# A change to a kernel

A Trainium2 kernel in Tile. Each change is traced through the code before it is run; then its result is given, and at the end why.

## The inputs

From the reference program:

~~~python
kernel_name = 'mk_prb_d2_jaxref_r4_c920f0'
~~~

The reference program's inputs, by name, type and shape:

~~~text
L0_attn_x: float32 [8, 512, 256]
L0_attn_W_in: float32 [1024, 256]
L0_attn_conv_w: float32 [512, 1, 4]
L0_attn_conv_b: float32 [512]
L0_attn_W_xproj: float32 [48, 512]
L0_attn_W_dt: float32 [512, 16]
L0_attn_b_dt: float32 [512]
L0_attn_A_log: float32 [512, 16]
L0_attn_D_param: float32 [512]
L0_attn_W_out: float32 [256, 512]
L0_ffn_w_gate: float32 [704, 256]
L0_ffn_w_up: float32 [704, 256]
L0_ffn_w_down: float32 [256, 704]
L1_attn_w_qkv: float32 [768, 256]
L1_attn_b_qkv: float32 [768]
L1_attn_w_out: float32 [256, 256]
L1_attn_b_out: float32 [256]
L1_ffn_wqkv: float32 [2, 256, 1536]
L1_ffn_q_scale: float32 [2, 64]
L1_ffn_k_scale: float32 [2, 64]
L1_ffn_wo: float32 [2, 512, 256]
L1_ffn_ln_g: float32 [2, 256]
L1_ffn_ln_b: float32 [2, 256]
L1_ffn_w1: float32 [2, 256, 1364]
L1_ffn_b1: float32 [2, 1364]
L1_ffn_w2: float32 [2, 682, 256]
L1_ffn_b2: float32 [2, 256]
~~~

## The kernel

This version passes the check below. Parts that the changes do not touch are left out, as marked.

~~~python
from contextlib import ExitStack
from itertools import chain
import concourse.bass as bass
import concourse.tile as tile
from concourse import mybir
from concourse.masks import make_identity
from concourse._compat import with_exitstack
FP = mybir.dt.float32
BF = mybir.dt.bfloat16
AF = mybir.ActivationFunctionType
ALU = mybir.AluOpType
AX = mybir.AxisListType
PSUM = bass.MemoryType.PSUM
DRAM = bass.MemoryType.DRAM
P = 128
NB, L, D = 8, 512, 256
NT = L // P
KC = D // P
DI, NS, DR = 512, 16, 16
NC = DI // P
FI = 704
FB = 88
QB = 16
NI = (FI + P - 1) // P
NH, HD, HP = 16, 16, 32
LH, LD = 8, 64
IN = LH * LD
DEPTH = 2
HID = 682
NHC = (HID + P - 1) // P
# ... lines 31 to 36 stand in the diff
    pe, dve, act, pool, sp = nc.tensor, nc.vector, nc.scalar, nc.gpsimd, nc.sync
    flip = [0]
    def evac(dst, src):
        flip[0] ^= 1
        if flip[0]:
# ... lines 42 to 89 stand in the diff
            while at * steps < (i + 1) * others:
                at += 1
                next(other, None)
        for _ in other:
            pass
    def alone(strand):
        for _ in strand:
            pass
    const = ctx.enter_context(tc.tile_pool(name="const", bufs=1))
    dram = ctx.enter_context(tc.tile_pool(name="dram", bufs=2, space=DRAM))
    ident = const.tile([P, P], FP, name="ident")
    make_identity(nc, ident)
    eps_t = const.tile([P, 1], FP, name="eps_t")
    pool.memset(eps_t, EPS)
    def load(p, src, shape, name, eng=sp):
        t = p.tile(shape, FP, name=name)
        eng.dma_start(t, src)
        return t
    def chunks(w):
        return w.rearrange("(k p) n -> p k n", p=P)
    x1_d = [dram.tile([P, NT, D], FP, tag=f"x1_{b}", bufs=1, name=f"x1_{b}") for b in range(NB)]
    with ExitStack() as s0:
        w0 = s0.enter_context(tc.tile_pool(name="w0", bufs=1))
        w1 = s0.enter_context(tc.tile_pool(name="io0", bufs=2))
        sm = s0.enter_context(tc.tile_pool(name="sm0", bufs=3))
# ... lines 115 to 128 stand in the diff
        w_xp = load(w0, chunks(a["w_xp"]), [P, NC, P], "w_xp")
        w_dt = w0.tile([RD + DR, DI], FP, name="w_dt")
        sp.dma_start(w_dt[RD:, :], a["w_dt"])
        b_dt = load(w0, a["b_dt"], [P, NC], "b_dt")
# ... lines 133 to 360 stand in the diff
        sm = s1.enter_context(tc.tile_pool(name="sm1", bufs=4, reuse_waits="tile"))
        one = s1.enter_context(tc.tile_pool(name="one1", bufs=1, reuse_waits="tile"))
        rot = s1.enter_context(tc.tile_pool(name="rot1", bufs=2, reuse_waits="tile"))
        pmm = s1.enter_context(tc.tile_pool(name="pmm1", bufs=6, space=PSUM, reuse_waits="tile"))
        po = s1.enter_context(tc.tile_pool(name="po1", bufs=2, space=PSUM, reuse_waits="tile"))
        def load_x1(b):
            t = w1.tile([P, NT, D], FP, tag="x1", name=f"x1s_{b}")
            sp.dma_start(t, x1_d[b])
            return t
        x1_first = load_x1(0)
        wq = load(w0, chunks(a["wq"]), [P, KC, D], "wq")
        wk = load(w0, chunks(a["wk"]), [P, KC, D], "wk")
        wv = load(w0, chunks(a["wv"]), [P, KC, D], "wv")
        bq = load(w0, a["bq"], [P, 4], "bq")
        bk = load(w0, a["bk"], [P, 4], "bk")
        even = load(w0, a["even"], [P, 2], "even")
        evenq = w0.tile([P, 2], FP, name="evenq")
        dve.tensor_scalar(evenq, even, 0.25, None, ALU.mult)
        dve.tensor_scalar(bq, bq, 0.25, None, ALU.mult)
        bv = load(w0, a["bv"].unsqueeze(0).to_broadcast([P, D]), [P, D], "bv")
        wao = load(w0, chunks(a["wao"]), [P, KC, D], "wao")
        bsum = load(w0, a["bao"].unsqueeze(0).to_broadcast([P, D]), [P, D], "bsum")
        b2l = rot.tile([P, L], FP, tag="rv", bufs=1, name="b2l")[:, :D]
        sp.dma_start(b2l, a["b2"][DEPTH - 1].unsqueeze(0).to_broadcast([P, D]))
        pool.tensor_tensor(bsum, bsum, b2l, ALU.add)
        nms = [w0.tile([P, 2, P], FP, name=f"nm{i}") for i in range(NT)]
        for nm in nms:
            pool.memset(nm, 0.0)
        identb = w0.tile([P, P], BF, name="identb")
        dve.tensor_copy(identb, ident)
        ones = w0.tile([P, P], FP, name="ones")
        pool.memset(ones, 1.0 / D)
        bv_t = w0.tile([P, NT, NH, HP], FP, name="bv_t")
        pool.memset(bv_t, 0.0)
        pool.memset(bv_t[:, :, :, HD : HD + 1], 1.0)
        raw = rot.tile([P, L], FP, tag="rv", bufs=1, name="raw_mask")[:, : 2 * P]
        raw = raw.rearrange("p (m n) -> p m n", n=P)
        sp.dma_start(raw, a["mask"].rearrange("m p n -> p m n"))
        msk = [w0.tile([P, 4, P], BF, name=f"mask{w}") for w in range(2)]
        for j in range(4):
            dve.tensor_copy(msk[0][:, j, :], raw[:, 1, :])
            dve.tensor_copy(msk[1][:, j, :], raw[:, j % 2, :])
        shapes = {
            "wqkv": [P, KC, 3 * IN], "tab": [P, 4, NT, LD], "wo": [P, IN // P, D],
            "wf1": [P, KC, 2 * HID], "wf2": [P, NHC, D],
        }
        lng, lnb, b1, b2c = [], [], [], []
        for l in range(DEPTH):
            lng.append(load(w0, a["lng"][l], [P, KC], f"lng{l}"))
            lnb.append(load(w0, a["lnb"][l], [P, KC], f"lnb{l}"))
            b1.append(load(w0, a["b1"][l], [P, 2, NHC], f"b1{l}"))
            b2c.append(load(w0, a["b2c"][l], [P, KC], f"b2c{l}"))
        held = {}
        def fetch(b, l, *tags):
            for tag in tags if b < NB else ():
                src = tab_d[l] if tag == "tab" else chunks(a[tag][l])
                held[tag] = one.tile(shapes[tag], FP, tag=tag, name=tag)
                sp.dma_start(held[tag], src)
        S0 = 8
        def stream(name, tag="s"):
            s = w1.tile([P, KC, L + S0], FP, tag=tag, name=name)
            pool.memset(s[:, 1, S0 - 1 : S0], 0.0)
            return s
        def shifted(s, k, t0=0, n=L):
            at = S0 + t0 - (k == 1)
            return s[:, k, at : at + n]
        def inv_sqrt(dst, src, bias=0.0):
            act.activation(dst, src, AF.Ln, bias=bias)
            act.activation(dst, dst, AF.Exp, scale=-0.5)
        def rows(g):
            return slice(g * HP, (g + 1) * HP)
        def both(x, j):
            return x.rearrange("p (j n) -> p j n", n=P)[:, 0 : j + 1 : j, :]
# ... lines 434 to 436 left out
        def proj(b):
            x1 = x1s[b] = load_x1(b) if b else x1_first
            xn = one.tile([P, NT, D], FP, tag="hn", name="xn")
            st = sm.tile([P, NT, 6], FP, tag="ln_st", bufs=2, name="ln_st")
            mv = sm.tile([P, NT, 2], FP, tag="ln_mv", bufs=2, name="ln_mv")
            rs = sm.tile([P, NT], FP, tag="ln_rs", bufs=2, name="ln_rs")
            for t in range(NT):
                dve.bn_stats(st[:, t, :], x1[:, t, :])
                dve.bn_aggr(mv[:, t, :], st[:, t, :])
            inv_sqrt(rs, mv[:, :, 1], eps_t)
            for t in range(NT):
                dve.tensor_scalar(
                    xn[:, t, :], x1[:, t, :], mv[:, t, 0:1], rs[:, t : t + 1], ALU.subtract, ALU.mult
                )
            yield
            s = ss_[b] = stream("s0", "s0")
            to_channels(xn, s[:, :, S0:], pmm, "mm")
            yield
            qt = one.tile([P, 4, L], FP, tag="bqt", name="qt")
            kt = one.tile([P, 4, L], FP, tag="bkt", name="kt")
            bs[b] = qt, kt
            for dst, wt, bias, sc in ((qt, wq, bq, evenq), (kt, wk, bk, even)):
                for j in range(KC):
                    ps = pmm.tile([P, L], FP, tag="mm", name="ps_qk")
# ... lines 461 to 465 left out
                    for e in range(2):
                        c = 2 * j + e
                        dve.tensor_scalar(
                            dst[:, c, :], ps, sc[:, e : e + 1], bias[:, c : c + 1], ALU.mult, ALU.add
                        )
                    yield
            for t in range(0, NT, 2):
                ps = pmm.tile([P, L], FP, tag="mm", name="ps_v")
# ... lines 474 to 479 left out
                for i in range(2):
                    dve.tensor_tensor(
                        bv_t[:, t + i, :, :HD], ps[:, i * D : (i + 1) * D].rearrange("p (h d) -> p h d", d=HD),
                        bv.rearrange("p (h d) -> p h d", d=HD), ALU.add,
                    )
                yield
        def smax(b, p):
            qt, kt = bs[b][:2]
            cs = (2 * p, 2 * p + 1)
            back = []
            def to_rows(w):
                pt = pmm.tile([P, L], FP, tag="mm", name="pt_nm")
                for i in range(2):
                    pe.transpose(pt[:, i * P : (i + 1) * P], nms[w][:, i, :], ident)
                qw = qt[:, cs[0] : cs[0] + 2, w * P : (w + 1) * P]
                dve.tensor_tensor(qw, qw, pt[:, : 2 * P].rearrange("p (c n) -> p c n", n=P), ALU.add)
            for w, part in ((1, cs), (2, cs), (3, cs), (0, cs[:1]), (0, cs[1:])):
                banks = [pmm.tile([P, L], FP, tag="mm", name="ps_s") for g in range(4)]
                for i, c in enumerate(part):
                    for g in range(4):
# ... lines 500 to 503 left out
                        else:
                            pe.matmul(halves(banks[g], i), q_, both(k_, w), start=True, stop=True)
                for g in range(4):
                    at = [i * P + g * HP + (1 - i) * HD for i in range(2)]
                    nm = nms[w].rearrange("p i n -> p (i n)")
                    if w == 0:
                        i = part[0] % 2
                        dve.tensor_reduce(nm[:, at[i] : at[i] + 1], banks[g], AX.X, ALU.max, negate=True)
                    else:
                        dve.tensor_reduce(
                            nm[:, at[0] : at[1] + 1 : at[1] - at[0]], banks[g].rearrange("p (i n) -> p i n", i=2),
                            AX.X, ALU.max, negate=True,
                        )
                if back:
                    to_rows(back.pop())
                if part != cs[:1]:
                    back.append(w)
                yield
            to_rows(0)
            yield
        def st(b, p):
            qt, kt = bs[b][:2]
            if p == 0:
                bs[b] += (one.tile([P, 4, L], FP, tag="bot", name="ot"),)
            ot = bs[b][2]
            late = []
            def values(c, js, pts, o):
                for i, j in enumerate(js):
                    for g in range(4):
                        h = 4 * c + g
                        v_ = bv_t[:, j, h, :]
                        dst = o[rows(g), :]
                        if j == 0:
                            pe.matmul(dst, v_, pts[g], start=True, stop=False)
                        else:
                            pe.matmul(both(dst, j), v_, halves(pts[g], i), start=False, stop=(j == NT - 1))
                if js[-1] == NT - 1:
                    evac(ot[:, c, :], o)
            for c in (2 * p, 2 * p + 1):
                for js in ((0,), (1, 2), (3,)):
                    banks = [pmm.tile([P, L], FP, tag="mm", name="ps_st") for g in range(4)]
                    n = L if js == (0,) else 2 * P * len(js)
                    for i, j in enumerate(js):
                        for g in range(4):
# ... lines 548 to 551 left out
                            else:
                                pe.matmul(halves(banks[g], i), k_, both(q_, j), start=True, stop=True)
                    pts = []
                    for g in range(4):
                        pt = rot.tile([P, L], FP, tag="pr", bufs=12, name="pt_e")
                        act.activation(pt[:, :n], banks[g][:, :n], AF.Exp)
# ... lines 558 to 566 left out
        def outer(b):
            ot, x1 = bs.pop(b)[2], x1s[b]
            for t in range(NT):
                ps = pmm.tile([P, L], FP, tag="mm", name="pt_o")
# ... lines 571 to 573 left out
                rs = sm.tile([P, NH], FP, tag="rs", name="rs")
                dve.reciprocal(rs, ph[:, :, HD])
                on = rot.tile([P, D], FP, tag="on", bufs=1, name="on")
# ... lines 577 to 581 left out
                ps = pmm.tile([P, L], FP, tag="mm", name="pt_on")
# ... lines 583 to 587 left out
                ps = pmm.tile([P, L], FP, tag="mm", name="ps_ao")
# ... lines 589 to 594 left out
        def qkv(b, l):
            tc.keep_in_program_order(act.preload_act_table_set("natural_log_exp_and_others"))
            s = ss_.pop(b)
            wqkv, tab = held["wqkv"], held["tab"]
# ... lines 599 to 602 left out
            hd = LD // 2
# ... lines 604 to 606 left out
                    pt = pmm.tile([P, L], FP, tag="mm", name="pt_qk")
# ... lines 608 to 615 left out
                    ps = pmm.tile([P, L], FP, tag="mm", name="ps_qkv")
# ... lines 617 to 628 left out
                    sq, r2 = (rot.tile([P, LH, LD], FP, tag="ht", bufs=6, name=n) for n in ("sq", "r2"))
# ... lines 630 to 646 left out
        def attn(b):
# ... lines 648 to 650 left out
            def scores(w, p):
# ... lines 652 to 655 left out
                    ps = pmm.tile([P, L], FP, tag="mm", name="ps_ls")
# ... lines 657 to 670 left out
                for r in range(2):
                    nm = sm.tile([P, 2], FP, tag="nm", name="nm")
                    rs = sm.tile([P, 2], FP, tag="lrs", bufs=6, name="lrs")
# ... lines 674 to 677 left out
                    for i in range(2):
                        at = slice(i * nk, (i + 1) * nk)
# ... lines 680 to 685 left out
            def scaled(w, p, keys, prs):
                nk = len(keys) * P
                for pr, rs in prs:
                    dve.reciprocal(rs, rs)
                    for i in range(2):
                        at = slice(i * nk, (i + 1) * nk)
                        dve.tensor_scalar(pr[:, at], pr[:, at], rs[:, i : i + 1], None, ALU.mult)
                return w, p, keys, prs
            def turn(w, p, keys, prs):
                prts = []
                for pr, rs in prs:
                    pt = pmm.tile([P, L], FP, tag="mm", name="pt")
                    n = 2 * len(keys) * P
                    for j in range(2 * len(keys)):
                        pe.transpose(pt[:, j * P : (j + 1) * P], pr[:, j * P : (j + 1) * P], ident)
                    prt = rot.tile([P, L], FP, tag="pr", bufs=12, name="prt")
                    evac(prt[:, :n], pt[:, :n])
                    prts.append(prt)
                return w, p, keys, prts
# ... lines 705 to 721 left out
            stages = [scores, scaled, turn, values]
            units = [(w, p) for w in range(NT) for p in range(2)]
            at = [None] * len(stages)
            for i in range(len(units) + len(stages) - 1):
                at = [units[i] if i < len(units) else None] + at[:-1]
# ... lines 727 to 730 left out
        def ffn(b, l):
# ... lines 732 to 735 left out
                ps = pmm.tile([P, L], FP, tag="mm", name="ps_wo")
# ... lines 737 to 745 left out
            pm = pmm.tile([P, L], FP, tag="mm", name="ps_mu")
# ... lines 747 to 751 left out
            pv = pmm.tile([P, L], FP, tag="mm", name="ps_var")
# ... lines 753 to 765 left out
            ht = []
            for c in range(NHC):
                m = min(P, HID - c * P)
                pa = pmm.tile([P, L], FP, tag="mm", name="ps_a")
                pg = pmm.tile([P, L], FP, tag="mm", name="ps_g")
# ... lines 771 to 777 left out
                ht.append(rot.tile([P, L], FP, tag="ht", bufs=6, name="ht"))
# ... lines 779 to 787 left out
                    ps = pmm.tile([P, L], FP, tag="mm", name="ps_w2")
# ... lines 789 to 801 left out
            for t in range(NT):
                cols = slice(t * P, (t + 1) * P)
                ps = pmm.tile([P, L], FP, tag="mm", name="ps_y")
# ... lines 805 to 820 left out
        for b in range(NB):
            more = b + 1 < NB
# ... lines 823 to 828 left out
def kernel(**inputs):
# ... lines 830 to 834 left out
    def cols(x):
# ... lines 836 to 848 left out
    half = np.arange(0, LD, 2, dtype=f)
# ... lines 850 to 853 left out
    scale = np.tile(base[None, :] ** ((tok - L // 2) / f(P // 2))[:, None], 2)
# ... lines 855 to 862 left out
    for at in PIECES:
# ... lines 864 to 914 left out
~~~

## The check

Each version is built for the chip and then run in the instruction-level simulator with its race detector on. The run must end, and the outputs must be finite and agree with the reference within bounds. A version can fail by a data race, a semaphore race, a deadlock, NaN or inf, wrong values, a read of memory that it has not written, or a refusal by the build. The simulator fills memory that was never written with NaN and refuses most reads of bytes that still belong to an earlier tile. Tile gives a tile its slot at its first write; tiles of one tag take their slots in the order in which the code first writes them, while other ready work may be reordered; a deadlock over slots is found when the kernel is built. The race detector takes semaphore waits and drains, with what follows from them, as order. Queue order serves between TensorE's matmuls and transposes, except in the row-tile case below; on another engine it does not order a compute instruction's write after an earlier compute instruction's read, whatever the distance. It also counts as data races, when nothing orders them, two engines on one PSUM bank and 32-partition quadrant, reads included; two matmuls from different row tiles of one tiling mode into one bank and quadrant; and two Pool instructions in which different Q7 cores both read or both write the same 16 partitions, the cores being counted from each operand's start partition. A wait on an engine's compute instruction covers its earlier compute instructions. Most reads of SBUF or PSUM bytes last written under another tensor's name are refused, padding included.

## Change 1, to the kernel above

~~~diff
--- before.py
+++ after.py
@@ -31,6 +31,13 @@
 RD, RC, PIECES = 32, 48, (0, 64, 96)
 EPS = 1e-5
 MASKED = -1e30
+class Ordered:
+    def __init__(self, tc, engine):
+        self.tc, self.engine = tc, engine
+    def __getattr__(self, name):
+        def issue(*args, **kwargs):
+            return self.tc.keep_in_program_order(getattr(self.engine, name)(*args, **kwargs))
+        return issue
 @with_exitstack
 def tile_kernel(ctx: ExitStack, tc: tile.TileContext, a: dict, out: bass.AP):
     nc = tc.nc
@@ -42,48 +49,12 @@
             dve.tensor_copy(dst, src)
         else:
             act.copy(dst, src)
-    def rsqrt(dst, var, eps):
-        act.activation(dst, var, AF.Sqrt, bias=eps)
-        dve.reciprocal(dst, dst)
-    def layernorm(x, xn, sm):
-        st = sm.tile([P, NT, 6], FP, tag="ln_st", name="ln_st")
-        mv = sm.tile([P, NT, 2], FP, tag="ln_mv", name="ln_mv")
-        rs = sm.tile([P, NT], FP, tag="ln_rs", name="ln_rs")
-        for t in range(NT):
-            dve.bn_stats(st[:, t, :], x[:, t, :])
-            dve.bn_aggr(mv[:, t, :], st[:, t, :])
-        rsqrt(rs, mv[:, :, 1], eps_t)
-        for t in range(NT):
-            dve.tensor_scalar(
-                xn[:, t, :], x[:, t, :], mv[:, t, 0:1], rs[:, t : t + 1], ALU.subtract, ALU.mult
-            )
     def to_channels(x, dst, ptr, tag="tr"):
         for k in range(KC):
             ps = ptr.tile([P, L], FP, tag=tag, name="ps_tr")
             for t in range(NT):
                 pe.transpose(ps[:, t * P : (t + 1) * P], x[:, t, k * P : (k + 1) * P], ident)
             evac(dst[:, k, :], ps)
-    def fp4(src, dst, p, f, q, sm):
-        n = f // QB
-        amax = sm.tile([P, FI // QB], FP, tag="q_amax", name="q_amax")[:p, :n]
-        sc = sm.tile([P, FI // QB], FP, tag="q_sc", name="q_sc")[:p, :n]
-        r = sm.tile([P, FI // QB], FP, tag="q_r", name="q_r")[:p, :n]
-        v = q.tile([P, FI], FP, tag="q_v", name="q_v")[:p, :f]
-        m = q.tile([P, FI], BF, tag="q_m", name="q_m")[:p, :f]
-        def blocks(x):
-            return x.rearrange("p (n b) -> p n b", b=QB)
-        def spread(x):
-            return x.unsqueeze(2).to_broadcast([p, n, QB])
-        dve.tensor_reduce(amax, blocks(src), AX.X, ALU.max, apply_absolute_value=True)
-        dve.tensor_scalar(sc, amax, 1.0 / 6.0, 1e-12, ALU.mult, ALU.max)
-        dve.reciprocal(r, sc)
-        dve.tensor_scalar(r, r, 1.0 - 2.0**-23, None, ALU.mult)
-        pool.tensor_tensor(blocks(v), blocks(src), spread(r), ALU.mult)
-        act.activation(m, v, AF.Abs, scale=2.0**22)
-        dve.tensor_scalar(m, m, (1.0 + 2.0**-7) * 2.0**22, None, ALU.max)
-        dve.tensor_tensor(v, v, m, ALU.add)
-        dve.tensor_tensor(v, v, m, ALU.subtract)
-        pool.tensor_tensor(blocks(dst), blocks(v), spread(sc), ALU.mult)
     def beside(main, other, steps, others):
         at, other = 0, iter(other)
         for i, _ in enumerate(main):
@@ -115,14 +86,16 @@
         one = s0.enter_context(tc.tile_pool(name="one0", bufs=1))
         rot = s0.enter_context(tc.tile_pool(name="rot0", bufs=3))
         q = s0.enter_context(tc.tile_pool(name="q0", bufs=2))
-        pmm = s0.enter_context(tc.tile_pool(name="pmm0", bufs=2, space=PSUM))
-        pb = s0.enter_context(tc.tile_pool(name="pb0", bufs=2, space=PSUM))
-        pda = s0.enter_context(tc.tile_pool(name="pda0", bufs=2, space=PSUM))
+        MM = 4
+        pmm = s0.enter_context(tc.tile_pool(name="pmm0", bufs=MM, space=PSUM))
+        pbu = s0.enter_context(tc.tile_pool(name="pbu0", bufs=3, space=PSUM))
         py = s0.enter_context(tc.tile_pool(name="py0", bufs=1, space=PSUM))
+        pe, dve, act, pool = (Ordered(tc, e) for e in (nc.tensor, nc.vector, nc.scalar, nc.gpsimd))
         def load_x(b):
-            t = w1.tile([P, NT, D], FP, tag="x", name=f"x_{b}")
+            t = w1.tile([P, NT, D], FP, tag="x", bufs=3, name=f"x_{b}")
             sp.dma_start(t, a["x"][b].rearrange("(t p) d -> p t d", p=P))
             return t
+        x_first = load_x(0)
         w_in = load(w0, chunks(a["w_in"]), [P, KC, 2 * DI], "w_in")
         conv_w = load(w0, a["conv_w"], [P, NC, 4], "conv_w")
         conv_b = load(w0, a["conv_b"], [P, NC], "conv_b")
@@ -133,228 +106,466 @@
         a_neg = load(w0, chunks(a["a_log"]), [P, NC, NS], "a_neg")
         d_par = load(w0, a["d_par"], [P, NC], "d_par")
         w_o = load(w0, chunks(a["w_o"]), [P, NC, D], "w_o")
-        act.activation(a_neg, a_neg, AF.Exp)
-        dve.tensor_scalar(a_neg, a_neg, -1.0, None, ALU.mult)
         sel = w0.tile([P, NS, P], BF, name="sel")
         every = w0.tile([P, NS], BF, name="every")
-        dve.tensor_copy(every, ident[:, :NS])
-        for at in PIECES[1:]:
-            dve.tensor_tensor(every, every, ident[:, at : at + NS], ALU.add)
-        for n in range(NS):
-            dve.tensor_copy(sel[:, n, :], every[:, n : n + 1].to_broadcast([P, P]))
+        def constants():
+            act.activation(a_neg, a_neg, AF.Exp)
+            dve.tensor_scalar(a_neg, a_neg, -1.0, None, ALU.mult)
+            dve.tensor_copy(every, ident[:, :NS])
+            for at in PIECES[1:]:
+                dve.tensor_tensor(every, every, ident[:, at : at + NS], ALU.add)
+            for n in range(NS):
+                dve.tensor_copy(sel[:, n, :], every[:, n : n + 1].to_broadcast([P, P]))
         w_g = w0.tile([P, KC, FI], FP, name="w_g")
         w_u = w0.tile([P, KC, FI], FP, name="w_u")
         w_d = w0.tile([P, NI, D], FP, name="w_d")
-        def inner_to_partitions(src, dst):
-            for c0, c1 in ((0, 4), (4, NI)):
+        def skewed(units, stages, every):
+            made = {}
+            stages = [s if isinstance(s, tuple) else (s, 0, 0) for s in stages]
+            for step in range((len(units) - 1) * every + len(stages)):
+                todo = [(i, stages[step - i * every]) for i in range(len(units)) if 0 <= step - i * every < len(stages)]
+                peak = held = 0
+                for _, (_, frees, takes) in todo:
+                    held += takes - frees
+                    peak = max(peak, held)
+                yield peak, held
+                for i, (f, _, _) in todo:
+                    made[i] = f(units[i], made.get(i))
+        def fp4_stages(p, f):
+            n = f // QB
+            def blocks(x):
+                return x.rearrange("p (n b) -> p n b", b=QB)
+            def spread(x):
+                return x.unsqueeze(2).to_broadcast([p, n, QB])
+            def scales(_, x):
+                amax = sm.tile([P, FI // QB], FP, tag="q_amax", name="q_amax")[:p, :n]
+                sc = sm.tile([P, FI // QB], FP, tag="q_sc", bufs=4, name="q_sc")[:p, :n]
+                r = sm.tile([P, FI // QB], FP, tag="q_r", name="q_r")[:p, :n]
+                dve.tensor_reduce(amax, blocks(x), AX.X, ALU.max, apply_absolute_value=True)
+                dve.tensor_scalar(sc, amax, 1.0 / 6.0, 1e-12, ALU.mult, ALU.max)
+                dve.reciprocal(r, sc)
+                dve.tensor_scalar(r, r, 1.0 - 2.0**-23, None, ALU.mult)
+                return x, sc, r
+            def divide(_, st):
+                x, sc, r = st
+                v = q.tile([P, FI], FP, tag="q_v", bufs=3, name="q_v")[:p, :f]
+                pool.tensor_tensor(blocks(v), blocks(x), spread(r), ALU.mult)
+                return x, sc, v
+            def magnitude(_, st):
+                m = q.tile([P, FI], BF, tag="q_m", name="q_m")[:p, :f]
+                act.activation(m, st[2], AF.Abs, scale=2.0**22)
+                return *st, m
+            def levels(_, st):
+                x, sc, v, m = st
+                dve.tensor_scalar(m, m, (1.0 + 2.0**-7) * 2.0**22, None, ALU.max)
+                dve.tensor_tensor(v, v, m, ALU.add)
+                dve.tensor_tensor(v, v, m, ALU.subtract)
+                return x, sc, v
+            def multiply(_, st):
+                x, sc, v = st
+                pool.tensor_tensor(blocks(x), blocks(v), spread(sc), ALU.mult)
+                return x
+            return [scales, divide, magnitude, levels, multiply]
+        def to_inner(dst, then=()):
+            def turn(src, c0, c1):
                 ps = pmm.tile([P, L], FP, tag="mm", name="ps_i")
                 for c in range(c0, c1):
                     n = min(P, FI - c * P)
                     pe.transpose(ps[:n, (c - c0) * P : (c - c0 + 1) * P], src[:, c * P : c * P + n], ident)
-                full = c1 - c0 - (c1 * P > FI)
-                evac(dst[:, c0 : c0 + full, :], ps[:, : full * P].rearrange("p (c n) -> p c n", n=P))
-                if c0 + full < c1:
-                    n = FI - (c1 - 1) * P
-                    evac(dst[:n, c1 - 1, :], ps[:n, full * P : (full + 1) * P])
+                return src, ps
+            def both(unit, st):
+                src, ps = st
+                out = dst(unit)
+                act.copy(out[:, :4, :], ps.rearrange("p (c n) -> p c n", n=P))
+                return out, turn(src, 4, NI)[1]
+            def last(unit, st):
+                out, ps = st
+                n = FI - (NI - 1) * P
+                act.copy(out[:, 4, :], ps[:, :P])
+                act.copy(out[:n, 5, :], ps[:n, P : 2 * P])
+                return out
+            return [(lambda _, src: turn(src, 0, 4), 0, 1), (both, 1, 1), (last, 1, 0)]
         def fp4_weights():
-            for name, dst in (("w_gate", w_g), ("w_up", w_u)):
+            def fetch(unit, _):
+                name, at = unit
+                raw = q.tile([P, FI], FP, tag="q_src", bufs=4, name="q_src")
+                if name == "w_down":
+                    sp.dma_start(raw, a[name][at * P : (at + 1) * P, :])
+                    return raw
+                raw = raw[:FB, : 2 * D]
                 src = a[name].rearrange("(j p) d -> p j d", p=FB)
-                for j in range(0, FI // FB, 2):
-                    raw = q.tile([P, FI], FP, tag="q_src", name="q_src")[:FB, : 2 * D]
-                    act.dma_start(raw.rearrange("p (j d) -> p j d", j=2), src[:, j : j + 2, :])
-                    fp4(raw, raw, FB, 2 * D, q, sm)
-                    ps = pmm.tile([P, L], FP, tag="mm", name="ps_w")
-                    for k in range(KC):
-                        for i in range(2):
-                            pe.transpose(
-                                ps[:, (2 * k + i) * FB : (2 * k + i + 1) * FB],
-                                raw[:, i * D + k * P : i * D + (k + 1) * P],
-                                ident[:FB, :FB],
-                            )
-                    evac(
-                        dst[:, :, j * FB : (j + 2) * FB],
-                        ps[:, : 4 * FB].rearrange("p (k n) -> p k n", k=KC),
-                    )
-                    yield
-            for r in range(D // P):
-                raw = q.tile([P, FI], FP, tag="q_src", name="q_src")
-                act.dma_start(raw, a["w_down"][r * P : (r + 1) * P, :])
-                fp4(raw, raw, P, FI, q, sm)
-                inner_to_partitions(raw, w_d[:, :, r * P : (r + 1) * P])
-                yield
+                sp.dma_start(raw.rearrange("p (j d) -> p j d", j=2), src[:, at : at + 2, :])
+                return raw
+            def idle(_, x):
+                return x
+            def turn(unit, raw):
+                ps = pmm.tile([P, L], FP, tag="mm", name="ps_w")
+                for k in range(KC):
+                    for i in range(2):
+                        pe.transpose(
+                            ps[:, (2 * k + i) * FB : (2 * k + i + 1) * FB],
+                            raw[:, i * D + k * P : i * D + (k + 1) * P],
+                            ident[:FB, :FB],
+                        )
+                return ps
+            def put(unit, ps):
+                name, at = unit
+                dst = w_g if name == "w_gate" else w_u
+                act.copy(
+                    dst[:, :, at * FB : (at + 2) * FB],
+                    ps[:, : 4 * FB].rearrange("p (k n) -> p k n", k=KC),
+                )
+            down = to_inner(lambda unit: w_d[:, :, unit[1] * P : (unit[1] + 1) * P])
+            units = [(name, j) for j in range(0, FI // FB, 2) for name in ("w_gate", "w_up")]
+            stages = [fetch, idle, *fp4_stages(FB, 2 * D), (turn, 0, 1), (put, 1, 0)]
+            yield from skewed(units, stages, 2)
+            units = [("w_down", r) for r in range(KC)]
+            yield from skewed(units, [fetch, idle, *fp4_stages(P, FI), *down], 3)
         tab_d = [dram.tile([P, 4, NT, LD], FP, tag=f"tab_{l}", bufs=1, name=f"tab_{l}") for l in range(DEPTH)]
         def rotary_tables():
             for l in range(DEPTH):
-                tab = one.tile([P, 4, NT, LD], FP, tag="tab", name="tab")
+                tab = rot.tile([P, 2, L], FP, tag="e", bufs=2, name="tab")
+                tab = tab.rearrange("p i (t d) -> p (i t) d", d=LD).rearrange("p (i t) d -> p i t d", t=NT)
                 sp.dma_start(tab, a["rotary"])
-                for i, name in ((0, "q_scale"), (2, "k_scale")):
-                    qs = sm.tile([P, LD], FP, tag="qs", bufs=2, name="qs")
-                    sp.dma_start(qs, a[name][l].unsqueeze(0).to_broadcast([P, LD]))
-                    if i == 0:
-                        dve.tensor_scalar(qs, qs, 8.0, None, ALU.mult)
-                    hd = LD // 2
-                    def by(cols):
-                        return qs[:, cols].unsqueeze(1).to_broadcast([P, NT, hd])
-                    lo, hi = slice(0, hd), slice(hd, LD)
+                qss = []
+                for name in ("q_scale", "k_scale"):
+                    qss.append(sm.tile([P, LD], FP, tag="qs", bufs=2, name="qs"))
+                    sp.dma_start(qss[-1], a[name][l].unsqueeze(0).to_broadcast([P, LD]))
+                yield 0, 0
+                yield 0, 0
+                dve.tensor_scalar(qss[0], qss[0], 8.0, None, ALU.mult)
+                hd = LD // 2
+                lo, hi = slice(0, hd), slice(hd, LD)
+                for i, qs in ((0, qss[0]), (2, qss[1])):
                     for at, cols, sc in ((i, lo, lo), (i, hi, hi), (i + 1, lo, hi), (i + 1, hi, lo)):
-                        dve.tensor_tensor(tab[:, at, :, cols], tab[:, at, :, cols], by(sc), ALU.mult)
+                        by = qs[:, sc].unsqueeze(1).to_broadcast([P, NT, hd])
+                        dve.tensor_tensor(tab[:, at, :, cols], tab[:, at, :, cols], by, ALU.mult)
+                        if cols is hi:
+                            yield 0, 0
                 sp.dma_start(tab_d[l], tab)
-                yield
-        made = {}
+                yield 0, 0
+        made, xs, u_, z_ = {}, {}, {}, {}
         def head(b):
-            x = load_x(b)
+            x = xs[b] = load_x(b) if b else x_first
+            yield 0, 0
+            yield 0, 0
+            st = sm.tile([P, NT, 6], FP, tag="ln_st", name="ln_st")
+            mv = sm.tile([P, NT, 2], FP, tag="ln_mv", name="ln_mv")
+            rs = sm.tile([P, NT], FP, tag="ln_rs", name="ln_rs")
+            for t in range(NT):
+                dve.bn_stats(st[:, t, :], x[:, t, :])
+                dve.bn_aggr(mv[:, t, :], st[:, t, :])
+                if t % 2:
+                    yield 0, 0
+            act.activation(rs, mv[:, :, 1], AF.Sqrt, bias=eps_t)
+            if b == 0:
+                constants()
+            yield 0, 0
+            dve.reciprocal(rs, rs)
             xn = w1.tile([P, NT, D], FP, tag="xn", name="xn")
-            layernorm(x, xn, sm)
+            for t in range(NT):
+                dve.tensor_scalar(
+                    xn[:, t, :], x[:, t, :], mv[:, t, 0:1], rs[:, t : t + 1], ALU.subtract, ALU.mult
+                )
+                if t % 2:
+                    yield 0, 0
             xt = w1.tile([P, KC, L], FP, tag="xt", name="xt")
-            to_channels(xn, xt, pmm, "mm")
-            yield
-            u = w1.tile([P, NC, L], FP, tag="u", name="u")
-            for c in range(NC):
+            made[b] = xn, xt
+            def turn(k, _):
+                ps = pmm.tile([P, L], FP, tag="mm", name="ps_tr")
+                for t in range(NT):
+                    pe.transpose(ps[:, t * P : (t + 1) * P], xn[:, t, k * P : (k + 1) * P], ident)
+                return ps
+            def put(k, ps):
+                act.copy(xt[:, k, :], ps)
+            yield from skewed(range(KC), [(turn, 0, 1), (put, 1, 0)], 1)
+            u = u_[b] = w1.tile([P, NC, L], FP, tag="u", name="u")
+            def project(c, _):
                 ps = pmm.tile([P, L], FP, tag="mm", name="ps_in")
                 for k in range(KC):
                     pe.matmul(
                         ps, w_in[:, k, c * P : (c + 1) * P], xt[:, k, :], start=(k == 0), stop=(k == KC - 1)
                     )
-                cv = rot.tile([P, L], FP, tag="t0", name="cv")
+                return ps
+            def tap(cv, ps, c, s):
+                dve.scalar_tensor_tensor(
+                    cv[:, s:], ps[:, : L - s], conv_w[:, c, 3 - s : 4 - s], cv[:, s:], ALU.mult, ALU.add
+                )
+            def taps01(c, ps):
+                cv = rot.tile([P, L], FP, tag="cv", name="cv")
                 dve.tensor_scalar(
                     cv, ps, conv_w[:, c, 3:4], conv_b[:, c : c + 1], ALU.mult, ALU.add
                 )
-                for s in range(1, 4):
-                    dve.scalar_tensor_tensor(
-                        cv[:, s:], ps[:, : L - s], conv_w[:, c, 3 - s : 4 - s], cv[:, s:], ALU.mult, ALU.add
-                    )
+                tap(cv, ps, c, 1)
+                return ps, cv
+            def taps23(c, st):
+                ps, cv = st
+                tap(cv, ps, c, 2)
+                tap(cv, ps, c, 3)
+                return cv
+            def silu(c, cv):
                 act.activation(u[:, c, :], cv, AF.Silu)
-                yield
+            yield from skewed(range(NC), [(project, 0, 1), taps01, (taps23, 1, 0), silu], 2)
+            yield 1, 1
             ps = pmm.tile([P, L], FP, tag="mm", name="ps_xp")
             for c in range(NC):
                 pe.matmul(ps, w_xp[:, c, :], u[:, c, :], start=(c == 0), stop=(c == NC - 1))
-            xd = w1.tile([P, L], FP, tag="xd", name="xd")
+            yield 0, -1
+            xd = w1.tile([P, L], FP, tag="xd", bufs=1, name="xd")
             act.copy(xd, ps)
             c_d = dram.tile([NS, L], FP, tag="c_d", name="c_d")
             sp.dma_start(c_d, xd[RC : RC + NS, :])
             bp = w1.tile([P, L], BF, tag="bp", name="bp")
             act.copy(bp, ps)
-            for at, more in ((PIECES[1], True), (PIECES[2], False)):
-                pool.tensor_tensor(xd[at:, :], xd[at:, :], bp[at:, :], ALU.subtract)
-                act.copy(bp[at:, :], xd[at:, :])
-            yield
+            yield 0, 0
+            def pieces():
+                for at in PIECES[1:]:
+                    pool.tensor_tensor(xd[at:, :], xd[at:, :], bp[at:, :], ALU.subtract)
+                    yield 0, 0
+                    act.copy(bp[at:, :], xd[at:, :])
+                    yield 0, 0
             delta = w1.tile([P, NC, L], FP, tag="delta", name="delta")
             du = w1.tile([P, NC, L], FP, tag="du", name="du")
-            for c in range(NC):
+            made[b] = xn, xt, bp, c_d, delta, du
+            def rank(c):
                 ps = pmm.tile([P, L], FP, tag="mm", name="ps_dt")
                 pe.matmul(ps, w_dt[RD:, c * P : (c + 1) * P], xd[RD : RD + DR, :], start=True, stop=True)
-                e = rot.tile([P, L], FP, tag="t0", name="e")
-                w = rot.tile([P, L], FP, tag="t1", name="w")
-                act.activation(e, ps, AF.Abs, bias=b_dt[:, c : c + 1])
+                return ps
+            def parts(c, e, ps):
+                act.activation(e[:, c % 2, :], ps, AF.Abs, bias=b_dt[:, c : c + 1])
                 act.activation(delta[:, c, :], ps, AF.Relu, bias=b_dt[:, c : c + 1])
+            def parts0(c0, ps):
+                e = rot.tile([P, 2, L], FP, tag="e", bufs=2, name="e")
+                parts(c0, e, ps)
+                return e, rank(c0 + 1)
+            def parts1(c0, st):
+                e, ps = st
+                parts(c0 + 1, e, ps)
                 act.activation(e, e, AF.Exp, scale=-1.0)
+                return e
+            def rests(c0, e):
+                w = du[:, c0 : c0 + 2, :]
                 dve.tensor_scalar(w, e, 1.0, None, ALU.add)
                 dve.scalar_tensor_tensor(e, w, 1.0, e, ALU.subtract, ALU.subtract)
+                return e
+            def logs(c0, e):
+                w = du[:, c0 : c0 + 2, :]
                 act.activation(w, w, AF.Ln)
-                pool.tensor_tensor(w, w, e, ALU.subtract)
-                pool.tensor_tensor(delta[:, c, :], delta[:, c, :], w, ALU.add)
-                pool.tensor_tensor(du[:, c, :], delta[:, c, :], u[:, c, :], ALU.mult)
-                yield
-            made[b] = x, xn, xt, u, bp, c_d, delta, du
+                return e
+            def sums(c0, e):
+                for i in range(2):
+                    w = du[:, c0 + i, :]
+                    pool.tensor_tensor(w, w, e[:, i, :], ALU.subtract)
+                return e
+            def deltas(i):
+                def f(c0, e):
+                    c = c0 + i
+                    pool.tensor_tensor(delta[:, c, :], delta[:, c, :], du[:, c, :], ALU.add)
+                    pool.tensor_tensor(du[:, c, :], delta[:, c, :], u[:, c, :], ALU.mult)
+                    return e
+                return f
+            rest = pieces()
+            stages = [
+                (lambda c0, _: rank(c0), 0, 1), (parts0, 1, 1), (parts1, 1, 0),
+                rests, logs, sums, deltas(0), deltas(1),
+            ]
+            for need in skewed(range(0, NC, 2), stages, 2):
+                next(rest, None)
+                yield need
         def ffn(b):
-            x, xn = made[b][:2]
-            xs = sums[b] = w1.tile([P, NT, D], FP, tag="xs", name="xs")
-            xq = one.tile([P, NT, D], FP, tag="xq", name="xq")
-            for t in range(0, NT, 2):
-                fp4(
-                    xn[:, t : t + 2, :].rearrange("p t d -> p (t d)"),
-                    xq[:, t : t + 2, :].rearrange("p t d -> p (t d)"),
-                    P, 2 * D, q, sm,
-                )
-                yield
+            x, xn = xs[b], made[b][0]
+            def first(i, _):
+                return xn[:, 2 * i : 2 * i + 2, :].rearrange("p t d -> p (t d)")
+            scales, *stages = fp4_stages(P, 2 * D)
+            yield from skewed(range(2), [lambda i, _: scales(i, first(i, _)), *stages], 1)
+            while b - 1 in busy:
+                yield 0, 0
+            busy.add(b)
             xqt = one.tile([P, KC, L], FP, tag="xqt", name="xqt")
-            to_channels(xq, xqt, pmm, "mm")
-            for t in range(NT):
-                h = q.tile([P, FI], FP, tag="q_src", name="h")
-                n = FI // 2
-                for half in range(2):
-                    cols = slice(half * n, (half + 1) * n)
-                    pg = pmm.tile([P, L], FP, tag="mm", name="ps_g")
-                    for k in range(KC):
-                        pe.matmul(
-                            pg[:, :n], xqt[:, k, t * P : (t + 1) * P], w_g[:, k, cols],
-                            start=(k == 0), stop=(k == KC - 1),
-                        )
-                    pu = pmm.tile([P, L], FP, tag="mm", name="ps_u")
-                    for k in range(KC):
-                        pe.matmul(
-                            pu[:, :n], xqt[:, k, t * P : (t + 1) * P], w_u[:, k, cols],
-                            start=(k == 0), stop=(k == KC - 1),
-                        )
-                    act.activation(h[:, cols], pg[:, :n], AF.Silu)
-                    dve.tensor_tensor(h[:, cols], h[:, cols], pu[:, :n], ALU.mult)
-                yield
-                fp4(h, h, P, FI, q, sm)
-                yield
-                ht = q.tile([P, NI, P], FP, tag="ht", name="ht")
-                inner_to_partitions(h, ht)
+            def turn_x(k, _):
+                ps = pmm.tile([P, L], FP, tag="mm", name="ps_tr")
+                for t in range(NT):
+                    pe.transpose(ps[:, t * P : (t + 1) * P], xn[:, t, k * P : (k + 1) * P], ident)
+                return ps
+            def put_x(k, ps):
+                act.copy(xqt[:, k, :], ps)
+            yield from skewed(range(KC), [(turn_x, 0, 1), (put_x, 1, 0)], 1)
+            n = FI // 2
+            def product(t, w, cols):
+                ps = pmm.tile([P, L], FP, tag="mm", name="ps_gu")
+                for k in range(KC):
+                    pe.matmul(
+                        ps[:, :n], xqt[:, k, t * P : (t + 1) * P], w[:, k, cols],
+                        start=(k == 0), stop=(k == KC - 1),
+                    )
+                return ps
+            def gate_up(half):
+                cols = slice(half * n, (half + 1) * n)
+                def gate(t, h):
+                    return h, product(t, w_g, cols)
+                def up(t, st):
+                    h, ps = st
+                    act.activation(h[:, cols], ps[:, :n], AF.Silu)
+                    if half and t == NT - 1:
+                        busy.remove(b)
+                    return h, product(t, w_u, cols)
+                def both(t, st):
+                    h, ps = st
+                    dve.tensor_tensor(h[:, cols], h[:, cols], ps[:, :n], ALU.mult)
+                    return h
+                return gate, up, both
+            def down(t, ht):
                 ps = pmm.tile([P, L], FP, tag="mm", name="ps_d")
                 for c in range(NI):
                     m = min(P, FI - c * P)
                     pe.matmul(
                         ps[:, :D], ht[:m, c, :], w_d[:m, c, :], start=(c == 0), stop=(c == NI - 1)
                     )
-                dve.tensor_tensor(xs[:, t, :], x[:, t, :], ps[:, :D], ALU.add)
-                yield
-        def scan(b):
-            x, xn, xt, u, bp, c_d, delta, du = made[b]
-            for c0 in range(0, NC, 2):
-                ys = [py.tile([P, L], FP, tag=f"y{i}", name=f"y{i}") for i in range(2)]
-                for n in range(NS):
-                    cb = rot.tile([P, L], FP, tag="cb", name="cb")
-                    sp.dma_start(cb, c_d[n].unsqueeze(0).to_broadcast([P, L]))
-                    bb = pb.tile([P, L], FP, tag="bb", name="bb")
-                    pe.matmul(bb, sel[:, n, :], bp, start=True, stop=True)
-                    hs = [rot.tile([P, L], FP, tag="h", bufs=6, name="hh") for i in range(2)]
-                    for i in range(2):
-                        dve.tensor_tensor(hs[i], du[:, c0 + i, :], bb, ALU.mult)
-                    for i in range(2):
-                        c = c0 + i
-                        da = pda.tile([P, L], FP, tag="da", name="da")
-                        act.activation(da, delta[:, c, :], AF.Exp, scale=a_neg[:, c, n : n + 1])
-                        hh = hs[i]
-                        dve.tensor_tensor_scan(hh, da, hh, 0.0, ALU.mult, ALU.add)
-                        pool.tensor_tensor(hh, hh, cb, ALU.mult)
-                        pe.matmul(ys[i], ident, hh, start=(n == 0), stop=(n == NS - 1))
-                    yield
-                for i in range(2):
-                    c = c0 + i
-                    ps = pmm.tile([P, L], FP, tag="mm", name="ps_z")
-                    for k in range(KC):
-                        pe.matmul(
-                            ps, w_in[:, k, DI + c * P : DI + (c + 1) * P], xt[:, k, :],
-                            start=(k == 0), stop=(k == KC - 1),
-                        )
-                    z = rot.tile([P, L], FP, tag="t1", name="z")
-                    act.activation(z, ps, AF.Silu)
-                    dve.scalar_tensor_tensor(
-                        u[:, c, :], u[:, c, :], d_par[:, c : c + 1], ys[i], ALU.mult, ALU.add
-                    )
-                    pool.tensor_tensor(u[:, c, :], u[:, c, :], z, ALU.mult)
-                yield
-            xs = sums.pop(b)
-            for t in range(NT):
+                return ps
+            def add(t, ps):
+                dve.tensor_tensor(x[:, t, :], x[:, t, :], ps[:, :D], ALU.add)
+            def begin(t, _):
+                return gate0(t, q.tile([P, FI], FP, tag="q_src", bufs=4, name="h"))
+            (gate0, up0, both0), (gate1, up1, both1) = gate_up(0), gate_up(1)
+            stages = [
+                (begin, 0, 1), (up0, 1, 1), (lambda t, st: gate1(t, both0(t, st)), 1, 1), (up1, 1, 1), (both1, 1, 0),
+                *fp4_stages(P, FI),
+                *to_inner(lambda t: q.tile([P, NI, P], FP, tag="ht", name="ht")), (down, 0, 1), (add, 1, 0),
+            ]
+            yield from skewed(range(NT), stages, 5)
+            done(b)
+        left, busy = {}, set()
+        def done(b):
+            left[b] = left.get(b, 2) - 1
+            if left[b] == 0:
+                act.dma_start(x1_d[b], xs.pop(b))
+        def output(b):
+            u, x = u_[b], xs[b]
+            def multiply(t, _):
                 ps = pmm.tile([P, L], FP, tag="mm", name="ps_o")
                 for c in range(NC):
                     pe.matmul(
                         ps[:, :D], u[:, c, t * P : (t + 1) * P], w_o[:, c, :],
                         start=(c == 0), stop=(c == NC - 1),
                     )
-                dve.tensor_tensor(xs[:, t, :], xs[:, t, :], ps[:, :D], ALU.add)
-            act.dma_start(x1_d[b], xs)
-        sums = {}
+                return ps
+            def add(t, ps):
+                dve.tensor_tensor(x[:, t, :], x[:, t, :], ps[:, :D], ALU.add)
+            yield from skewed(range(NT), [(multiply, 0, 1), (add, 1, 0)], 1)
+            done(b)
+        STEPS = NC * NS // 2
+        decays, spreads, hs, cs, ys = {}, {}, {}, {}, {}
+        def at(g):
+            b, s = divmod(g, STEPS)
+            c, n = divmod(s, NS // 2)
+            return b, c, 2 * n
+        def fetch_c(g):
+            b, c, n = at(g)
+            cs[g] = rot.tile([P, 2, L], FP, tag="cb", bufs=3, name="cb")
+            sp.dma_start(cs[g], made[b][3][n : n + 2, :].unsqueeze(0).to_broadcast([P, 2, L]))
+        def decay(g):
+            b, c, n = at(g)
+            decays[g] = []
+            for i in range(2):
+                da = rot.tile([P, L], FP, tag="da", bufs=4, name="da")
+                act.activation(da, made[b][4][:, c, :], AF.Exp, scale=a_neg[:, c, n + i : n + i + 1])
+                decays[g].append(da)
+        def spread_b(g, i):
+            b, c, n = at(g)
+            bu = pbu.tile([P, L], FP, tag="bu", name="bu")
+            pe.matmul(bu, sel[:, n + i, :], made[b][2], start=True, stop=True)
+            spreads.setdefault(g, []).append(bu)
+        def scan(g, i):
+            b, c, n = at(g)
+            if i == 0:
+                hs[g] = rot.tile([P, 2, L], FP, tag="h", bufs=3, name="hh")
+            bu = spreads[g][i]
+            dve.tensor_tensor(bu, made[b][5][:, c, :], bu, ALU.mult)
+            dve.tensor_tensor_scan(hs[g][:, i, :], decays[g][i], bu, 0.0, ALU.mult, ALU.add)
+        def times_c(g):
+            pool.tensor_tensor(hs[g], hs[g], cs.pop(g), ALU.mult)
+        def sum_states(g):
+            b, c, n = at(g)
+            if n == 0:
+                ys[b, c] = py.tile([P, L], FP, tag="y", name="y")
+            for i in range(2):
+                pe.matmul(
+                    ys[b, c], ident, hs[g][:, i, :], start=(n + i == 0), stop=(n + i == NS - 1)
+                )
+            del hs[g], decays[g], spreads[g]
+        def z_part(b, c, part):
+            if part == 0:
+                ps = z_[b, c] = pmm.tile([P, L], FP, tag="mm", name="ps_z")
+                xt = made[b][1]
+                for k in range(KC):
+                    pe.matmul(
+                        ps, w_in[:, k, DI + c * P : DI + (c + 1) * P], xt[:, k, :],
+                        start=(k == 0), stop=(k == KC - 1),
+                    )
+            elif part == 1:
+                z = rot.tile([P, L], FP, tag="z", bufs=2, name="z")
+                act.activation(z, z_[b, c], AF.Silu)
+                z_[b, c] = z
+            elif part == 2:
+                u = u_[b][:, c, :]
+                dve.scalar_tensor_tensor(u, u, d_par[:, c : c + 1], ys.pop((b, c)), ALU.mult, ALU.add)
+            else:
+                u = u_[b][:, c, :]
+                pool.tensor_tensor(u, u, z_.pop((b, c)), ALU.mult)
         for _ in head(0):
             pass
+        total = NB * STEPS
+        fetch_c(0)
+        fetch_c(1)
+        decay(0)
+        spread_b(0, 0)
+        spread_b(0, 1)
+        starts = {}
+        def start(g, strand):
+            starts.setdefault(g, []).append(strand)
         for b in range(NB):
-            rest = [ffn(b)] + ([head(b + 1)] if b + 1 < NB else [])
-            if b == 0:
-                rest = [fp4_weights(), *rest, rotary_tables()]
-            beside(scan(b), chain(*rest), 34, 24 if b else 36)
+            g = b * STEPS
+            start(g + 18 if b == 0 else g + 6 if b == 1 else g - 4, (ffn, b))
+            if b + 1 < NB:
+                start(g, (head, b + 1))
+            start(g + STEPS + 4, (output, b))
+        start(0, (fp4_weights,))
+        start(STEPS + 2, (rotary_tables,))
+        active, held = {}, 0
+        g = 0
+        while g < total or active or any(s >= g for s in starts):
+            for f, *args in starts.pop(g, []):
+                active[f(*args)] = 0, 0
+            now = g < total
+            gates = {g - (b * NC + c + 1) * (NS // 2) : (b, c) for b in range(NB) for c in range(NC)}
+            if now:
+                if g + 2 < total:
+                    fetch_c(g + 2)
+                if g + 1 < total:
+                    decay(g + 1)
+                    spread_b(g + 1, 0)
+            if 2 in gates:
+                z_part(*gates[2], 2)
+            if now:
+                scan(g, 0)
+            if 0 <= g - 1 < total:
+                times_c(g - 1)
+            for part, d in ((3, 3), (1, 1), (0, 0)):
+                if d in gates:
+                    z_part(*gates[d], part)
+            for s, (peak, kept) in list(active.items()):
+                if held + peak < MM:
+                    held += kept
+                    active[s] = next(s, None)
+                    if active[s] is None:
+                        del active[s]
+            if now:
+                scan(g, 1)
+            if 0 <= g - 2 < total:
+                sum_states(g - 2)
+            if g + 1 < total:
+                spread_b(g + 1, 1)
+            g += 1
     with ExitStack() as s1:
         w0 = s1.enter_context(tc.tile_pool(name="w1", bufs=1, reuse_waits="tile"))
         w1 = s1.enter_context(tc.tile_pool(name="io1", bufs=2, reuse_waits="tile"))
~~~

### Trace

1. The hunks in order, without judgement.
 - Class `Ordered` wraps an engine, passing every instruction through `keep_in_program_order`.
 - `rsqrt`, `layernorm` and `fp4` leave; `to_channels` and `evac` stay.
 - Pools: `pmm` 4 banks, `pbu` 3, `py` 1; `pb` and `pda` go. `x` gets 3 slots.
 - The constants move into `constants()`. `skewed` runs staged units and yields PSUM (peak, net).
 - fp4, transposes, weights, rotary tables, head, ffn and output become stages. Quantised `xn` and the sums in `x` are in place.
 - The scan becomes a loop over g, with tags `cb` 3, `da` 4, `h` 3, `bu` 3, `y` 1, and strands gated by `held + peak < MM`.

2. PSUM space: 4 + 3 + 1 = 8 banks, exactly the eight that the Trainium skill gives per partition. Every tile is [P, 512] fp32, one bank.

3. SBUF space in bytes per partition.
 - w0: 8192+64+32+2048+2048+32+256+32+4096+4096+32+5632+5632+6144 = 38336.
 - w1: x 12288, xn 8192, xt 8192, u 16384, xd 2048, bp 2048, delta 16384, du 16384 = 81920.
 - one: 4096. rot: cv 6144, e 8192, cb 12288, da 8192, h 12288, z 4096 = 51200.
 - q: 8448+2816+11264+6144 = 28672. sm about 2912, const 544.
 - Total 207680 against about 208 KiB. It fits by about 5,100.

4. Does a scan read `delta` before its head finished writing? Tile takes dependencies in code order, so a late head would give stale values. STEPS = 4*16/2 = 32. Head b+1 starts at relative 0. Yields before its last `skewed`: 2+2+1+2+3+10+3 = 23, so step s executes at relative 24+s. `deltas(0)` for channel 0 is step 6, relative 30. `decay` for the next sample runs at relative 31. That is one trip of slack and no room for a stall: at a delay of one, `decay` precedes the strand in the trip. Channel 1 lands at 31 and is needed at 39; channels 2 and 3 at 32 and 33. `bp` pieces end by relative 28. Everything rests on the gate never stalling a head.

5. Gate counts. A head holds one bank at relative 8-9, 11-18, 21 and 24-27. ffn's main part holds 2,2,1,2,0 by step modulo 5 when full. Output holds one at relative 5-8. fp4_weights holds at most one.
 - First block: weights plus head, at most 2; ffn(0) holds one at 25-26. Head(1) never stalls.
 - g=38: ffn(0) step 10 takes two beside output's one: 3. g=40: ffn drops to 1, head(2) takes: 3. g=41: ffn(0) step 13 needs one more, 3+1 is not below 4, so ffn(0) stalls one trip. Head(2) has peak 0 and advances.
 - Going on: g=44 reaches 3, g=49 reaches 3, g=53 head takes to 2, g=56 head takes to 1. Head(2) is on time.

6. Later blocks. ffn(1) waits on `busy` until ffn(0)'s step 18 at g=47; its main step s is at 51+s. ffn(2) waits until 69, main at 73+s. Head(3) takes at 72 (total 3), 75 (2), 85 (2), 88 (3): no stall. From ffn(3) on, main step s is at relative 6+s: relative 8 gives 3, 16 gives 3, 21 gives 3, 24 gives 3. Heads never stall, so the one-trip slack of step 4 holds.

7. `pmm` with z: `z_part` 0 takes a bank at gate 0 and `z_part` 1 reads it at gate 1. Strands hold at most 3, so live tiles stay at 4, and every last reader is earlier in code than the write that needs its slot.

8. `bu`: at g, tiles (g,0), (g,1), (g+1,0) make 3; `spread_b(g+1, 1)` comes after `scan(g, 0)` and `scan(g, 1)`. `y`: the last `sum_states` of channel c is at 8(c+1)+1; `z_part` 2 reads at 8(c+1)+2, ahead of that trip's `sum_states`, which writes the next y. `h`: g, g-1, g-2 fill 3 slots. `cb`: `fetch_c(g + 2)` needs slot g-1, whose reader `times_c(g - 1)` stands later in code. Is that a cycle? The fetch is on `sp`, which is not `Ordered`, and `times_c(g - 1)` needs nothing from it, so Pool advances and frees the slot.

9. q tags. `q_v` has 3: at g=41 ffn(0) unit 1 plus two units of ffn(1) make 3; g=63 and g=95 also 3. `q_m` has 2: at g=41 the stalled ffn(0) holds one and ffn(1) unit 0 one; at 42 levels of ffn(0) come first. `q_src` has 4: unit i+4 fetches at step 2i+8, unit i is turned at 2i+7; later at most 3. `q_sc` peaks at 3. No ordered engine waits for itself.

10. Reuse of w1 tiles. `xn` of sample 0 is last read about g=27 and head(2) writes at 37. `u` is read by output until relative 8, the new one written at 14. x(0) is stored about g=58, x(3) loads at 64. In-place `xn` quantising starts after its head's transposes. `done` stores x only after both strands. The `tab` tiles of tag `e` end by g=48; head(2) needs them at 57.

11. Operands. `tensor_tensor(bu, du, bu)` and the scan have one PSUM input and fp32 output, within the PSUM rules of the Trainium skill. No Pool operand is in PSUM. The Pool pieces of `xd` at 64 then 96 use different cores, but the ACT copy of `bp[at:, :]` between them brings waits. `ht` rows 64-127 of chunk 5 are unwritten, and `ht[:m, c, :]` does not read them. `w_g` is complete at g=21 and first read at 28; `w_d` at 36, read at 42.

12. The names `pe, dve, act, pool` stay rebound in the second phase, so that phase is ordered too. Could a slot there need a later instruction of the same engine? Its `pr` tag of 12 slots is shared by two strands, and the deciding lines are left out. The printed lines show `banks` of 4 consumed before each yield with 6 slots, and no cycle.

13. Weighing: the riskiest access is `decay` at relative 31 reading `delta[:, 0]` written at relative 30. It is closed by the `held + peak < MM` counts, in which only ffn(0) stalls. The remaining doubt is a build deadlock from ordering in the second phase. The forecast is a pass.

Verdict before the run: it passes the check (chance of passing: 73 in 100).

### Result

The version passed the check.

## Why change 1 passed

A near version deadlocked:

~~~text
DeadlockException: Deadlock detected!
Tile qs_2266 (needed by I-2267, InstDMACopy from kernel.py::232) is waiting for a slot of tag 'qs' (without tag= or offset=, a tile's tag is its name) of pool 'sm0' (bufs=2); all of that tag's slots are held by qs_2008, qs_2010.
Tile x_3_2468 (needed by I-2469, InstDMACopy from kernel.py::96) is waiting for a slot of tag 'x' of pool 'io0' (bufs=3); all of that tag's slots are held by x_0_102, x_1_296, x_2_1305.
Tile xqt_1744 (needed by I-1837, InstTensorCopy from kernel.py::39) is waiting for a slot of tag 'xqt' (without tag= or offset=, a tile's tag is its name) of pool 'one0' (bufs=1); all of that tag's slots are held by xqt_1047.
[cut]
~~~

From that version to this one:

~~~diff
--- before.py
+++ after.py
@@ -225,5 +225,6 @@
         def rotary_tables():
             for l in range(DEPTH):
-                tab = one.tile([P, 4, NT, LD], FP, tag="xqt", name="tab")
+                tab = rot.tile([P, 2, L], FP, tag="e", bufs=2, name="tab")
+                tab = tab.rearrange("p i (t d) -> p (i t) d", d=LD).rearrange("p (i t) d -> p i t d", t=NT)
                 sp.dma_start(tab, a["rotary"])
                 qss = []
@@ -378,4 +379,7 @@
             scales, *stages = fp4_stages(P, 2 * D)
             yield from skewed(range(2), [lambda i, _: scales(i, first(i, _)), *stages], 1)
+            while b - 1 in busy:
+                yield 0, 0
+            busy.add(b)
             xqt = one.tile([P, KC, L], FP, tag="xqt", name="xqt")
             def turn_x(k, _):
@@ -403,4 +407,6 @@
                     h, ps = st
                     act.activation(h[:, cols], ps[:, :n], AF.Silu)
+                    if half and t == NT - 1:
+                        busy.remove(b)
                     return h, product(t, w_u, cols)
                 def both(t, st):
@@ -429,5 +435,5 @@
             yield from skewed(range(NT), stages, 5)
             done(b)
-        left = {}
+        left, busy = {}, set()
         def done(b):
             left[b] = left.get(b, 2) - 1
@@ -525,5 +531,5 @@
             start(g + STEPS + 4, (output, b))
         start(0, (fp4_weights,))
-        start(STEPS + 20, (rotary_tables,))
+        start(STEPS + 2, (rotary_tables,))
         active, held = {}, 0
         g = 0
~~~

The easiest place to break is the single slot of `xqt`. Every ACT and PE instruction here is held in code order, so if the first `put_x` of sample b+1 stands before the last `xqt` reader of sample b, `product(t, w_u, cols)` at t=3 in the second half, ACT waits there for that reader, and PE must reach it without ACT's later work. `while b - 1 in busy` holds the strand. `busy.remove(b)` runs just before that product is emitted in the same call. Recounted: ffn(0) removes itself at g=47, and ffn(1) writes `xqt` first at g=49.

Without the gate, the counts put the first write at g=47, while PSUM gating delays ffn(0)'s last product to g=49. The message names this: `xqt_1744`, needed by a copy issued through `Ordered`, waits for `xqt_1047`. The slot-owner part is pinned. The return edge is likely: PE needs a `pmm` slot whose ACT reader stands behind the blocked copy. The message is cut and does not show it.

The old `tab` also used tag `xqt`; its wait, and then that of `qs`, likely follow. It now uses tag `e`, with the same 4096 bytes. The rule comes from the code and the message: an ordered engine must not need a slot freed only through its own later work. The near version gave no program.

On a chip. No chip run of this version is shown, and a pass in the simulator leaves that open.

The trace in hindsight. The timing account in steps 4 to 6 decided the forecast. Its PSUM counts recompute, including ffn(0)'s single stall at g=41, `deltas(0)` at relative 30 and `decay` at 31. Step 6 places the `busy` release at g=47 correctly, but uses it only for timing. No step names the single `xqt` slot or asks what ordering would do if its write came early, so the risk that the near run exposes was left unexamined; step 9 covers only q tags. Step 12 rested on left-out lines, and the build and simulator pass settles its deadlock doubt. The passing run shows no stale `delta`.

To carry over. When instructions of interleaved strands are pinned to program order, check for each single-slot tag they share that the next strand's first write is emitted after the previous strand's last read, with PSUM stalls counted in.
